# A change to a kernel

A Trainium2 kernel in raw Bass. Each change is traced through the code before it is run; then its result is given, and at the end why.

## The inputs

From the reference program:

~~~python
kernel_name = 'mk_adj_preln_d2_adj_r2_8cb5dd'
_drawn_inputs = setup_inputs
def setup_inputs(seed: int=0):
    np.random.seed(seed)
    _w = jnp.asarray
    def _rec_inputs():
        import jax
        import jax.numpy as jnp
        _gk = jax.random.key(seed)
        x = -9.806e-05 + 1 * jax.random.normal(jax.random.fold_in(_gk, 1), (4096, 64), jnp.float32)
        _a = jax.random.bernoulli(jax.random.fold_in(_gk, 2), 0.00390625, (4096, 4096))
        _a = jnp.logical_or(_a, jnp.swapaxes(_a, -1, -2))
        _a = jnp.logical_or(_a, jnp.eye(4096, dtype=bool))
        adj = _a.astype(jnp.int32)
        return (x, adj)
    x, adj = _rec_inputs()
    def _L0_gnn_setup():
        import jax, jax.numpy as jnp
        import numpy as np
        ALPHA = 0.2
        NEG_BIG = -9000000000000000.0
        key = jax.random.key(seed)
        k1, k2, k3, k4, k5 = jax.random.split(key, 5)
        N, M, F_in, F_out = (4096, 4096, 64, 64)
        item_embs = jax.random.normal(k1, (N, F_in), dtype=jnp.float32)
        entity_embs = jax.random.normal(k2, (M, F_in), dtype=jnp.float32)
        adj = jax.random.randint(k3, (N, M), 0, 2, dtype=jnp.int32)
        W = jax.random.normal(k4, (F_in, F_out), dtype=jnp.float32)
        a = jax.random.normal(k5, (2 * F_out, 1), dtype=jnp.float32)
        return {'item_embs': item_embs, 'entity_embs': entity_embs, 'adj': adj, 'W': W, 'a': a}
    _L0_gnn_all = _L0_gnn_setup()
    _L0_gnn_in = {k: v for k, v in _L0_gnn_all.items() if k in ('entity_embs', 'W', 'a')}
    del _L0_gnn_all
    def _L1_gnn_setup():
        import jax, jax.numpy as jnp
        import numpy as np
        N = 8192
        D = 64
        key = jax.random.key(seed)
        k1, k2, k3 = jax.random.split(key, 3)
        x = jax.random.normal(k1, (N, D), dtype=jnp.float32)
        adj_mat = jax.random.randint(k2, (N, N), 0, 2, dtype=jnp.int32)
        U = jax.random.normal(k3, (D, D), dtype=jnp.float32)
        return {'x': x, 'adj_mat': adj_mat, 'U': U}
    _L1_gnn_all = _L1_gnn_setup()
    _L1_gnn_in = {k: v for k, v in _L1_gnn_all.items() if k in ('U',)}
    del _L1_gnn_all
    return {'x': x, 'adj': adj, 'L0_gnn_entity_embs': _L0_gnn_in['entity_embs'], 'L0_gnn_W': _L0_gnn_in['W'], 'L0_gnn_a': _L0_gnn_in['a'], 'L1_gnn_U': _L1_gnn_in['U']}
def setup_inputs(seed=0):
    import zlib
    import numpy as np
    out = dict(_drawn_inputs(seed))
    spreads = {}
    factors = {}
    for name, (base, spread) in spreads.items():
        noise = np.random.default_rng([zlib.crc32(name.encode()), seed]).standard_normal(out[name].shape)
        drawn = base * np.exp(spread * noise) if base else spread * noise
        out[name] = jnp.asarray(drawn.astype(out[name].dtype))
    for name, factor in factors.items():
        out[name] = (out[name] * factor).astype(out[name].dtype)
    return out
~~~

## The kernel

This version passes the check below. Parts that the changes do not touch are left out, as marked.

~~~python
# ... lines 1 to 4 stand in the diff
    fp32, fp16, bf16, fp8 = mybir.dt.float32, mybir.dt.float16, mybir.dt.bfloat16, mybir.dt.float8e4
    uint8 = mybir.dt.uint8
    ALU = mybir.AluOpType
    ACT = mybir.ActivationFunctionType
    AX = mybir.AxisListType
    P = 128
    N, D = x.shape
    M = V.shape[0]
    NC = M // P
    R = 125
    NB = 33
# ... lines 16 to 19 left out
    H2SCALE = 4096.0
    BIG = float(2 ** 26)
    ROUND = 1.5 * 2 ** 23 * 8
# ... lines 23 to 28 stand in the diff
    PARTS = 4
    def first_row(b):
# ... lines 31 to 40 stand in the diff
    v_view = V.rearrange("(c p) d -> p c d", p=P)
    x_short = bass.AP(tensor=x.tensor, offset=x.offset, ap=[[D, P], [(R - 1) * D, SHORT], [1, D]])
    ctx = ExitStack()
    with ctx:
# ... lines 45 to 48 left out
        def sem(name):
            return ctx.enter_context(nc.semaphore(name))
        adj_sb = sb("adj_sb", [P, NB, M], fp8)
        t_row = sb("t_row", [P, M])
        arena = sb("arena", [P, 4, 1024])
        junk = sb("junk", [P, HALF], uint8)
        v_sb = sb("v_sb", [P, NC, D])
        bi = sb("bi", [P, BI_SLOTS, 8, R], bf16)
        x_sb = sb("x_sb", [P, NB, D])
        g_sb = sb("g_sb", [P, NB, D])
        scratch = sb("scratch", [P, 1000])
        buf_a = sb("buf_a", [P, 8, D])
        buf_b = sb("buf_b", [P, 8, D])
        turn = sb("turn", [P, 8, 32])
        ident = sb("ident", [P, P])
# ... lines 64 to 70 left out
        ones32 = sb("ones32", [P, 32])
        ones16 = sb("ones16", [P, 32], bf16)
        sel4 = sb("sel4", [P, 4])
# ... lines 74 to 82 left out
        stat_a = sb("stat_a", [P, NB])
        stat_b = sb("stat_b", [P, NB])
        stat_c = sb("stat_c", [P, NB])
        minus_half = sb("minus_half", [P, NB])
        g_max = sb("g_max", [P, 2, NB])
        empty = sb("empty", [P, NB])
        s08 = sb("s08", [P, NB])
        neg_t = sb("neg_t", [P, 8])
        low_t = sb("low_t", [P, 8])
        r1_hi = sb("r1_hi", [P, 8], bf16)
        den8 = sb("den8", [P, 8])
# ... lines 94 to 99 stand in the diff
        h2 = g_sb[:, :, :].rearrange("p b d -> p (b d)").bitcast(fp16).rearrange("p (b d) -> p b d", d=2 * D)
        a_all = buf_a[0:D, 0:2, :]
        w_times_a = buf_a[0:D, 2:4, :]
        w_sb = buf_a[0:D, 4, :]
        u_sb = buf_b[0:D, 0:2, :].rearrange("p h d -> p (h d)")
        mean_w = buf_b[:, 2:4, :].rearrange("p h d -> p (h d)")
        q = [ps(f"q{i}", [P, 2, 512]) for i in range(Q_SLOTS)]
        att = ps("att", [P, 512])
        den = ps("den", [P, 512])
# ... lines 109 to 115 stand in the diff
        wa_product, wa_summed, wa_repeated = sem("wa_product"), sem("wa_summed"), sem("wa_repeated")
        wa_rows, wa_rows_copied = sem("wa_rows"), sem("wa_rows_copied")
        v_weighted_pool, v_weighted_dve, t_summed = sem("v_weighted_pool"), sem("v_weighted_dve"), sem("t_summed")
        t_hi_done, t_split, t_scaled, t_min_done = sem("t_hi_done"), sem("t_split"), sem("t_scaled"), sem("t_min_done")
        t_min_turned, t_low_done, shift_one_done = sem("t_min_turned"), sem("t_low_done"), sem("shift_one_done")
        t_slack_done = sem("t_slack_done")
        shift_made, shift_done, t_made = sem("shift_made"), sem("shift_done"), sem("t_made")
        t_copied_act, t_copied_dve = sem("t_copied_act"), sem("t_copied_dve")
        v_summed, vmean_done = sem("v_summed"), sem("vmean_done")
        relued, seeded = sem("relued"), sem("seeded")
        u_turned, u_copied = sem("u_turned"), sem("u_copied")
        sum1_done, mean1_done, centred, squared = sem("sum1_done"), sem("mean1_done"), sem("centred"), sem("squared")
        squares_summed, var1_done, rstd1_done = sem("squares_summed"), sem("var1_done"), sem("rstd1_done")
        h1_done, x_lowered = sem("h1_done"), sem("x_lowered")
        h1_weighted, s_done = sem("h1_weighted"), sem("s_done")
        guarded, neg_t_done, low_t_done, r1_done = sem("guarded"), sem("neg_t_done"), sem("low_t_done"), sem("r1_done")
        r1_rounded, r1_hi_done, r1_ready, guard_joined = (sem("r1_rounded"), sem("r1_hi_done"), sem("r1_ready"),
                                                         sem("guard_joined"))
        shifts_turned, bi_made, a_made, a_copied = sem("shifts_turned"), sem("bi_made"), sem("a_made"), sem("a_copied")
        masked, summed, exped, weighed = sem("masked"), sem("summed"), sem("exped"), sem("weighed")
        att_copied, den_copied, natural = sem("att_copied"), sem("den_copied"), sem("natural")
        ev_done, g_done = sem("ev_done"), sem("g_done")
        den_done, rden_done, hp_done, hpg_done = sem("den_done"), sem("rden_done"), sem("hp_done"), sem("hpg_done")
        ex_done, pos_done, x1_done = sem("ex_done"), sem("pos_done"), sem("x1_done")
        sum2_done, mean2_done, cen2_done, sq2_done = sem("sum2_done"), sem("mean2_done"), sem("cen2_done"), sem("sq2_done")
        squares2_summed, var2_done, rstd2_done = sem("squares2_summed"), sem("var2_done"), sem("rstd2_done")
        h2_done, hi_done, lo_done = sem("h2_done"), sem("hi_done"), sem("lo_done")
        counted, deg_copied, deg_natural, rdeg_done = sem("counted"), sem("deg_copied"), sem("deg_natural"), sem("rdeg_done")
        gathered, agg_copied, product_done = sem("gathered"), sem("agg_copied"), sem("product_done")
        scaled, fin_done = sem("scaled"), sem("fin_done")
# ... lines 146 to 163 stand in the diff
        CENTRE_0, SQUARED_0, VARIANCE_0, SCALED_0 = 2, 4, 6, 9
        MEAN_V, REDUCE_V, TURN_U, COPY_U = 2, 8, 7, 10
        def guards_at(i, c):
            if i + 1 >= NI:
                return []
            first, last = GROUPS[i + 1]
            pieces = [(b, h) for b in range(first, last) for h in range(2)]
            n = len(pieces)
            return [pieces[k] for k in range(n) if k * 26 // n == c]
        def width(n):
# ... lines 174 to 178 left out
        def deg_t(k):
            return arena[:, k, 0:500]
        def agg_t(n):
            return t_row[:, n % 8 * 512:n % 8 * 512 + width(n)]
        @block.sync
        def _(sp):
            sp.dma_start(w_sb, W[:, :]).then_inc(wa_in, 16)
            sp.dma_start(x_sb[:, 0:SHORT, :], x_short).then_inc(x_in, 16)
            sp.dma_start(x_sb[0:R, SHORT:NB, :], x[EDGE:N, :].rearrange("(k p) d -> p k d", p=R)).then_inc(x_in, 16)
            for h in range(2):
                sp.dma_start(u_sb[:, h * D:(h + 1) * D], U[:, :]).then_inc(u_in, 16)
            for n, (b0, b1) in enumerate(CHUNKS):
                rows = rows_of(b0)
                sp.wait_ge(fin_done, n + 1)
                sp.dma_start(out[first_row(b0):first_row(b0) + (b1 - b0) * rows, :].rearrange("(k p) d -> p k d", p=rows),
                             x_sb[0:rows, b0:b1, :]).then_inc(out_stored, 16)
# ... lines 195 to 201 stand in the diff
            nc.gpsimd.affine_select(out=ident[:, :], in_=ident[:, :], compare_op=ALU.not_equal, fill=1.0,
                                    base=0, pattern=[[-1, P]], channel_multiplier=1).then_inc(consts, 1)
            nc.gpsimd.memset(minus_half[:, :], -0.5).then_inc(consts, 1)
# ... lines 205 to 210 stand in the diff
                pool.wait_ge(wa_rows_copied, 2)
                if k == 0:
                    pool.wait_ge(consts, 6)
                else:
                    pool.wait_ge(v_weighted_pool, 1)
                nc.gpsimd.tensor_tensor(v_wa[:, chunks, :], v_sb[:, chunks, :],
                                        wa_row[:, 1:2, :].to_broadcast([P, NC // PARTS, D]), ALU.mult).then_inc(v_weighted_pool, 1)
# ... lines 218 to 224 stand in the diff
                if i == 0:
                    pool.wait_ge(v_weighted_pool, 2)
                elif i == 1:
                    pool.wait_ge(h1_weighted, 1)
                else:
                    pool.wait_ge(h1_weighted, i)
                pool.wait_ge(var1_done, i + 1)
                nc.gpsimd.tensor_tensor(stat_c[0:R, b0:b1], stat_b[0:R, b0:b1], minus_half[0:R, b0:b1], ALU.pow)\
                    .then_inc(rstd1_done, 1)
            def weigh_h(i):
                b0, b1 = GROUPS[i]
                nb = b1 - b0
                if i == 0:
                    pool.wait_ge(rstd1_done, 1)
                elif i == 1:
                    pool.wait_ge(g_done, 1)
# ... lines 241 to 243 left out
                nc.gpsimd.tensor_tensor(buf_a[0:R, 0:nb, :], g_sb[0:R, b0:b1, :], wa_row[0:R, 0:1, :].to_broadcast([R, nb, D]),
                                        ALU.mult).then_inc(h1_weighted, 1)
            def base(i):
# ... lines 247 to 249 left out
                pool.wait_ge(h1_weighted, i + 1)
                pool.wait_ge(rstd1_done, min(i + 2, NI))
# ... lines 252 to 254 left out
                nc.gpsimd.tensor_tensor(buf_b[0:R, 0:nb, :], wide(empty[0:R, b0:b1], nb),
                                        vmean[0:R, :].unsqueeze(1).to_broadcast([R, nb, D]), ALU.mult).then_inc(ev_done, 1)
                pool.wait_ge(ev_done, i + 1)
                nc.gpsimd.tensor_tensor(g_sb[0:R, b0:b1, :], g_sb[0:R, b0:b1, :], buf_b[0:R, 0:nb, :], ALU.add)\
                    .then_inc(g_done, 1)
            def close(i):
                b0, b1 = GROUPS[i]
                nb = b1 - b0
                pool.wait_ge(g_done, min(i + 2, NI))
                if i == NI - 1:
                    pool.wait_ge(lo_done, i)
                pool.wait_ge(hp_done, i + 1)
                nc.gpsimd.tensor_tensor(buf_a[0:R, 0:nb, :], buf_a[0:R, 0:nb, :], g_sb[0:R, b0:b1, :], ALU.add)\
# ... lines 268 to 270 left out
                nc.gpsimd.tensor_tensor(buf_a[0:R, 0:nb, :], x_sb[0:R, b0:b1, :], wide(stat_a[0:R, b0:b1], nb), ALU.subtract)\
# ... lines 272 to 276 left out
                pool.wait_ge(rstd2_done, i + 1)
                pool.wait_ge(hi_done, i + 1)
                nc.gpsimd.tensor_tensor(h2[0:R, b0:b1, D:2 * D], buf_a[0:R, 0:nb, :], h2[0:R, b0:b1, 0:D], ALU.subtract)\
# ... lines 280 to 300 stand in the diff
            weigh_h(3)
            power(4)
# ... lines 303 to 309 left out
        def _(act):
            act.dma_start(a_all.rearrange("p h d -> p (h d)"), a.rearrange("m o -> (m o)").partition_broadcast(D))\
                .then_inc(wa_in, 16)
# ... lines 313 to 321 stand in the diff
                    .then_inc(wa_repeated, 1)
            def square1(i):
                b0, b1 = GROUPS[i]
# ... lines 325 to 331 left out
                nc.scalar.activation(scratch[0:R, 0:(b1 - b0) * D], g_sb[0:R, b0:b1, :].rearrange("p b d -> p (b d)"), ACT.Square)\
                    .then_inc(squared, 1)
            def lower(i):
                b0, b1 = GROUPS[i]
                act.wait_ge(centred, i + 1)
                nc.scalar.activation(x_sb[0:R, b0:b1, :], x_sb[0:R, b0:b1, :], ACT.Copy, bias=-1.0).then_inc(x_lowered, 1)
            act.wait_ge(wa_rows, 1)
            for h in range(2):
                nc.scalar.activation(wa_row[:, h, :], att[:, h * D:(h + 1) * D], ACT.Copy, scale=(1.0 - SLOPE, 1.0)[h])\
                    .then_inc(wa_rows_copied, 1)
            act.wait_ge(t_summed, PARTS)
            nc.scalar.activation(b_col[:, :], t_col[:, :], ACT.Copy, scale=1.0 - SLOPE).then_inc(t_scaled, 1)
            nc.scalar.activation(t02[:, :], t_col[:, :], ACT.Copy, scale=SLOPE).then_inc(t_scaled, 1)
            nc.scalar.activation(minus_b[:, :], t_col[:, :], ACT.Copy, scale=SLOPE - 1.0).then_inc(t_scaled, 1)
# ... lines 346 to 349 left out
                nc.scalar.activation(t_row[:, g * 512:(g + 1) * 512], banks[g], ACT.Identity, bias=shift[:, 0:1])\
                    .then_inc(t_copied_act, 1)
# ... lines 352 to 378 stand in the diff
                act.wait_ge(g_done, min(i + 2, NI))
                nc.scalar.activation(buf_b[0:R, 0:nb, :], buf_a[0:R, 0:nb, :], ACT.Exp).then_inc(ex_done, 1)
            def square2(i):
                nb = GROUPS[i][1] - GROUPS[i][0]
                act.wait_ge(cen2_done, i + 1)
                nc.scalar.activation(buf_b[0:R, 0:nb, :], buf_a[0:R, 0:nb, :], ACT.Square).then_inc(sq2_done, 1)
            def high(i):
                b0, b1 = GROUPS[i]
                act.wait_ge(h2_done, i + 1)
# ... lines 388 to 394 stand in the diff
                    return
                act.wait_ge(summed, sums_to(n + 1))
                nc.scalar.activation(e_part(n % E_SLOTS, nb), e_part(n % E_SLOTS, nb), ACT.Exp, bias=t02[:, c:c + 1])\
                    .then_inc(exped, 1)
            def relu(n):
                i, c = TILES[n]
                nb = GROUPS[i][1] - GROUPS[i][0]
                act.wait_ge(a_copied, i + 1)
                if n == FIRST_ON_ACT:
                    act.wait_ge(seeded, 1)
                else:
                    act.wait_ge(exped, n - 1)
# ... lines 407 to 412 stand in the diff
                    if c == COPY_ATT:
                        copy_att(i - 1)
# ... lines 415 to 420 left out
                if i == 0:
# ... lines 422 to 424 left out
                    if c == COPY_U:
                        act.wait_ge(u_turned, 1)
                        nc.scalar.activation(uu[:, :], z[:, 0, 0:D], ACT.Copy, scale=1.0 / H2SCALE).then_inc(u_copied, 1)
# ... lines 428 to 439 left out
            def copy_counts(k):
                act.wait_ge(counted, k + 1)
                rows, columns = (32, R - 1) if len(COUNTS[k]) == 1 else (P, 4 * R)
                nc.scalar.activation(deg_t(k)[0:rows, 0:columns], count_banks[k][0:rows, 0:columns], ACT.Copy)\
                    .then_inc(deg_copied, 1)
            act.wait_ge(weighed, NC * NI)
# ... lines 446 to 451 left out
            for n in range(len(CHUNKS)):
                act.wait_ge(gathered, n + 1)
                if n >= 8:
                    act.wait_ge(product_done, n - 7)
# ... lines 456 to 462 stand in the diff
            for k in range(4):
                nc.vector.memset(sel4[32 * k:32 * k + 1, k:k + 1], 1.0).then_inc(sel_made, 1)
            dve.wait_ge(wa_in, 32)
            nc.vector.tensor_tensor(w_times_a, a_all, w_sb.unsqueeze(1).to_broadcast([D, 2, D]), ALU.mult)\
                .then_inc(wa_product, 1)
            dve.wait_ge(wa_product, 1)
            nc.vector.tensor_reduce(wa_sb[:, :], w_times_a, AX.X, ALU.add).then_inc(wa_summed, 1)
            dve.wait_ge(consts, 2)
            nc.vector.tensor_scalar(turn[0:R, :, 0:29], ident[0:R, 96:R].unsqueeze(1).to_broadcast([R, 8, 29]), BIG, None, ALU.mult)\
                .then_inc(consts_dve, 1)
            for s in range(BI_SLOTS):
                nc.vector.tensor_scalar(bi[0:96, s, :, :], ident[0:96, 0:R].unsqueeze(1).to_broadcast([96, 8, R]), BIG, None, ALU.mult)\
                    .then_inc(consts_dve, 1)
            def centre(i):
                b0, b1 = GROUPS[i]
                mean, part_x = stat_a[0:R, b0:b1], x_sb[0:R, b0:b1, :]
                nc.vector.tensor_reduce(mean, part_x, AX.X, ALU.add).then_inc(sum1_done, 1)
                dve.wait_ge(sum1_done, i + 1)
                nc.vector.tensor_scalar(mean, mean, 1.0 / D, None, ALU.mult).then_inc(mean1_done, 1)
                dve.wait_ge(mean1_done, i + 1)
                nc.vector.tensor_tensor(g_sb[0:R, b0:b1, :], part_x, wide(mean, b1 - b0), ALU.subtract).then_inc(centred, 1)
            def variance(i):
# ... lines 485 to 490 left out
                nc.vector.tensor_scalar(var, var, 1.0 / D, EPS, ALU.mult, ALU.add).then_inc(var1_done, 1)
# ... lines 492 to 525 left out
            nc.vector.tensor_scalar(t_slack[:, :], t_low[:, :], -float(M) * (1.0 - SLACK), None, ALU.mult).then_inc(t_slack_done, 1)
            dve.wait_ge(t_slack_done, 1)
            nc.vector.scalar_tensor_tensor(out=shift_one[:, :], in0=t_low[:, :], scalar=-float(M) * (1.0 + SLACK), in1=t_slack[:, :],
                                           op0=ALU.mult, op1=ALU.max).then_inc(shift_one_done, 1)
# ... lines 530 to 532 left out
            nc.vector.tensor_scalar(shift[:, :], z[:, 1, 0:1], 1.0, None, ALU.add).then_inc(shift_done, 1)
            variance(0)
            dve.wait_ge(shift_done, 1)
            for g in range(1, NG, 2):
                dve.wait_ge(t_made, g + 1)
                nc.vector.tensor_scalar(t_row[:, g * 512:(g + 1) * 512], banks[g], shift[:, 0:1], None, ALU.add)\
                    .then_inc(t_copied_dve, 1)
                if g == 3:
                    scale(0)
# ... lines 542 to 548 stand in the diff
                    dve.wait_ge(adj_in[b], 16)
                order = b * 2 + h
                if order >= 1:
                    dve.wait_ge(guarded, order)
                nc.vector.tensor_tensor_reduce(out=junk[0:R, :], in0=adj_bytes[0:R, b, half], in1=t_row[0:R, half], scale=1.0 / ONE,
                                               scalar=0.0, op0=ALU.mult, op1=ALU.max, accum_out=g_max[0:R, h, b:b + 1])\
                    .then_inc(guarded, 1)
            def sum_s(i):
                b0, b1 = GROUPS[i]
                dve.wait_ge(h1_weighted, i + 1)
                nc.vector.tensor_reduce(s08[0:R, b0:b1], buf_a[0:R, 0:b1 - b0, :], AX.X, ALU.add).then_inc(s_done, 1)
            def row_shifts(i):
                b0, b1 = GROUPS[i]
# ... lines 562 to 566 left out
                nc.vector.tensor_scalar(neg_t[0:R, 0:nb], top, -1.0, shift[0:R, 0:1], ALU.mult, ALU.add).then_inc(neg_t_done, 1)
# ... lines 568 to 570 left out
                nc.vector.scalar_tensor_tensor(out=low_t[0:R, 0:nb], in0=neg_t[0:R, 0:nb], scalar=SLOPE, in1=s08[0:R, b0:b1],
                                               op0=ALU.mult, op1=ALU.add).then_inc(low_t_done, 1)
# ... lines 573 to 577 left out
                whole = turn[0:R, 0:nb, 30:31].rearrange("p b o -> p (b o)")
                nc.vector.tensor_scalar(whole, neg_t[0:R, 0:nb], ROUND, ROUND, ALU.add, ALU.subtract).then_inc(r1_rounded, 1)
# ... lines 580 to 582 left out
                nc.vector.tensor_tensor(turn[0:R, 0:nb, 31:32].rearrange("p b o -> p (b o)"), whole, r1_hi[0:R, 0:nb], ALU.subtract)\
                    .then_inc(r1_ready, 1)
            def scores(n, nb, i, c):
# ... lines 586 to 588 left out
                    dve.wait_ge(t_scaled, 3)
                if n >= E_SLOTS:
# ... lines 591 to 627 stand in the diff
                part_x = x_sb[0:R, b0:b1, :]
                dve.wait_ge(hpg_done, i + 1)
                dve.wait_ge(x_lowered, i + 1)
                nc.vector.scalar_tensor_tensor(out=part_x, in0=buf_a[0:R, 0:nb, :], scalar=0.0, in1=part_x,
                                               op0=ALU.max, op1=ALU.add).then_inc(pos_done, 1)
                dve.wait_ge(ex_done, i + 1)
                dve.wait_ge(pos_done, i + 1)
                nc.vector.scalar_tensor_tensor(out=part_x, in0=buf_b[0:R, 0:nb, :], scalar=1.0, in1=part_x,
                                               op0=ALU.min, op1=ALU.add).then_inc(x1_done, 1)
                dve.wait_ge(x1_done, i + 1)
                nc.vector.tensor_reduce(stat_b[0:R, b0:b1], part_x, AX.X, ALU.add).then_inc(sum2_done, 1)
                dve.wait_ge(sum2_done, i + 1)
                nc.vector.tensor_scalar(stat_a[0:R, b0:b1], stat_b[0:R, b0:b1], 1.0 / D, None, ALU.mult).then_inc(mean2_done, 1)
            def spread(i):
                b0, b1 = GROUPS[i]
                var = stat_b[0:R, b0:b1]
                dve.wait_ge(sq2_done, i + 1)
                nc.vector.tensor_reduce(var, buf_b[0:R, 0:b1 - b0, :], AX.X, ALU.add).then_inc(squares2_summed, 1)
                dve.wait_ge(squares2_summed, i + 1)
                nc.vector.tensor_scalar(var, var, H2SCALE ** -2 / D, EPS * H2SCALE ** -2, ALU.mult, ALU.add).then_inc(var2_done, 1)
            def scale2(i):
                b0, b1 = GROUPS[i]
                part_a = buf_a[0:R, 0:b1 - b0, :]
                dve.wait_ge(rstd2_done, i + 1)
# ... lines 652 to 659 stand in the diff
                    guard(b, h)
                if not ON_ACT[n]:
                    scores(n, GROUPS[i][1] - GROUPS[i][0], i, c)
# ... lines 663 to 710 left out
            for n, (b0, b1) in enumerate(CHUNKS):
# ... lines 712 to 715 left out
                nc.vector.tensor_tensor(buf_a[0:rows, 0:nb, :], z[0:rows, n % 2, 0:nb * D].rearrange("p (k d) -> p k d", d=D),
                                        rdeg[0:rows, b0:b1].unsqueeze(2).to_broadcast([rows, nb, D]), ALU.mult).then_inc(scaled, 1)
                dve.wait_ge(scaled, n + 1)
                nc.vector.scalar_tensor_tensor(out=x_sb[0:rows, b0:b1, :], in0=buf_a[0:rows, 0:nb, :], scalar=0.0,
                                               in1=x_sb[0:rows, b0:b1, :], op0=ALU.max, op1=ALU.add).then_inc(fin_done, 1)
        @block.tensor
        def _(pe):
            def turn_over(out_ap, in_ap, rows):
                return nc.tensor.transpose(out_ap, in_ap, ident[0:rows, 0:rows])
            pe.wait_ge(consts, 6)
            pe.wait_ge(sel_made, 5)
            pe.wait_ge(wa_repeated, 2)
            for h in range(2):
                last = nc.tensor.matmul(att[:, h * D:(h + 1) * D], wa_rep[:, h, :], ident[0:D, 0:D], start=True, stop=True)
            last.then_inc(wa_rows, 1)
# ... lines 731 to 737 stand in the diff
                    nc.tensor.matmul(z[:, 1, 0:1], mean_w[0:1, :], shift_one[:, :], start=True, stop=True).then_inc(shift_made, 1)
                if banks[g] is banks[4]:
# ... lines 740 to 742 left out
                for c in range(g * G, g * G + G):
                    to = banks[g][:, c % G * P:(c % G + 1) * P]
                    nc.tensor.matmul(to, t_hi[:, c:c + 1].to_broadcast([P, P]), ident16[:, :], start=True, stop=False)
                    last = nc.tensor.matmul(to, t_lo[:, c:c + 1].to_broadcast([P, P]), ident16[:, :], start=False, stop=True)
                last.then_inc(t_made, 1)
            def mean_v(k):
                if k == 0:
                    pe.wait_ge(a_copied, 1)
                    pe.wait_ge(bi_made, 1)
                last = nc.tensor.matmul(z[:, 1, :], mean_w, v_sb[:, 8 * k:8 * k + 8, :].rearrange("p c d -> p (c d)"),
                                        start=(k == 0), stop=(k == 3))
                if k == 3:
                    last.then_inc(v_summed, 1)
            def turn_u():
                pe.wait_ge(u_in, 32)
                turn_over(z[:, 0, 0:D], u_sb, D).then_inc(u_turned, 1)
            def turn_shifts(i):
                pe.wait_ge(r1_ready, i + 1)
                pe.wait_ge(a_copied, max(i, 1))
                if i == 1:
                    pe.wait_ge(vmean_done, 1)
# ... lines 764 to 772 stand in the diff
                pe.wait_ge(s_done, i + 1)
                if i == 0:
                    pe.wait_ge(t_copied_act, NG // 2)
                    pe.wait_ge(t_copied_dve, NG // 2)
# ... lines 777 to 793 stand in the diff
                if ON_ACT[n]:
# ... lines 795 to 805 stand in the diff
                e = arena[:, n % E_SLOTS, :]
                pe.wait_ge(exped, n + 1)
                if c == 0 and i >= 1:
# ... lines 809 to 840 stand in the diff
            for n, (i, c) in enumerate(TILES):
                mask(n, i, c)
                if n >= 2:
                    attend(n - 2, *TILES[n - 2])
# ... lines 845 to 858 left out
            def count(k):
                pe.wait_ge(exped, len(TILES))
                for b in range(NB):
                    for quarter, n in enumerate(COUNTS[k]):
                        first = first_row(CHUNKS[n][0])
                        last = nc.tensor.matmul(count_banks[k][32 * quarter:32 * quarter + 32, 0:width(n)], ones16[0:rows_of(b), :],
                                                adj_sb[0:rows_of(b), b, first:first + width(n)], start=(b == 0), stop=(b == NB - 1))
                last.then_inc(counted, 1)
# ... lines 867 to 877 left out
            def gather(n):
                first = first_row(CHUNKS[n][0])
# ... lines 880 to 883 left out
                for b in range(NB):
# ... lines 885 to 889 left out
                    last = nc.tensor.matmul(gather_banks[n % 6][:, 0:width(n)], h2[0:rows, b, :],
                                            adj_sb[0:rows, b, first:first + width(n)], start=(b == 0), stop=(b == NB - 1))
                last.then_inc(gathered, 1)
            def product(n):
# ... lines 894 to 902 left out
                for k in range(b1 - b0):
                    last = nc.tensor.matmul(z[0:rows, n % 2, k * D:(k + 1) * D], agg_t(n)[:, k * rows:(k + 1) * rows], uu[:, :],
# ... lines 905 to 929 left out
    for i, (shape, dtype) in enumerate(_OUTS):
# ... lines 931 to 935 left out
~~~

## The check

Each version is built for the chip and then run in the instruction-level simulator with its race detector on. The run must end, and the outputs must be finite and agree with the reference within bounds. A version can fail by a data race, a semaphore race, a deadlock, NaN or inf, wrong values, a read of memory that it has not written, or a refusal by the build. The simulator fills memory that was never written with NaN and refuses most reads of bytes that still belong to an earlier tile.

## Change 1, to the kernel above

~~~diff
--- before.py
+++ after.py
@@ -1,4 +1,5 @@
 from contextlib import ExitStack
+import numpy as np
 import concourse.bass as bass
 from concourse import mybir
 def graph_layers_kernel(nc: bass.Bass, x, adj, V, W, a, U, out):
@@ -23,6 +24,8 @@
     HALF = M // 2
     SLACK = 2.0 ** -10
     ONE = 56.0
+    FOUR_ONES = float(np.array([0x38383838], dtype=np.uint32).view(np.float32)[0])
+    ONES_FIRST = 9
     E_SLOTS, Q_SLOTS, BI_SLOTS = 3, 2, 2
     G = 4
     NG = NC // G
@@ -31,10 +34,10 @@
         return b * (R - 1) if b <= SHORT else EDGE + (b - SHORT) * R
     def rows_of(b):
         return R - 1 if b < SHORT else R
-    GROUPS = [(0, 1)] + [(1 + 8 * i, 9 + 8 * i) for i in range(4)]
+    GROUPS = [(0, 4), (4, 9)] + [(9 + 8 * i, 17 + 8 * i) for i in range(3)]
     NI = len(GROUPS)
     TILES = [(i, c) for i in range(NI) for c in range(NC)]
-    ON_ACT = [GROUPS[i][1] - GROUPS[i][0] > 1 and c % 2 == 1 for i, c in TILES]
+    ON_ACT = [c % 2 == 1 for i, c in TILES]
     FIRST_ON_ACT = ON_ACT.index(True)
     CHUNKS = [(4 * i, 4 * i + 4) for i in range(7)] + [(28, 29), (29, 33)]
     LN_PARTS = [(0, 1), (1, 9), (9, 17), (17, 25), (25, 33)]
@@ -94,6 +97,7 @@
         rden8 = sb("rden8", [P, 8])
         rdeg = sb("rdeg", [P, NB])
         adj_bytes = adj_sb[:, :, :].rearrange("p b m -> p (b m)").bitcast(uint8).rearrange("p (b m) -> p b m", m=M)
+        adj_words = adj_sb[:, :, :].rearrange("p b m -> p (b m)").bitcast(fp32).rearrange("p (b m) -> p b m", m=M // 4)
         a_row = arena[:, 3, 0:1000]
         v_wa = arena[:, 0:2, :].rearrange("p s c -> p (s c)").rearrange("p (c d) -> p c d", d=D)
         wa_rep = scratch[0:D, 0:2 * P].rearrange("p (h c) -> p h c", h=2)
@@ -109,7 +113,7 @@
         z = ps("z", [P, 2, 512])
         banks = [q[0][:, 0, :], q[0][:, 1, :], q[1][:, 0, :], q[1][:, 1, :], att[:, :], den[:, :], z[:, 0, :], z[:, 1, :]]
         adj_in = [sem(f"adj_in{b}") for b in range(NB)]
-        ones_in, wa_in, u_in, out_stored = sem("ones_in"), sem("wa_in"), sem("u_in"), sem("out_stored")
+        ones_set, wa_in, u_in, out_stored = sem("ones_set"), sem("wa_in"), sem("u_in"), sem("out_stored")
         v_in = [sem(f"v_in{i}") for i in range(PARTS)]
         x_in = sem("x_in")
         consts, consts_dve, sel_made = sem("consts"), sem("consts_dve"), sem("sel_made")
@@ -146,18 +150,29 @@
         block = ctx.enter_context(nc.Block())
         def wide(col, n, d=D):
             return col.unsqueeze(2).to_broadcast([R, n, d])
-        def halves(nb):
-            return [(0, 0, nb)] if nb == 1 else [(0, 0, nb // 2), (1, nb // 2, nb // 2)]
         def part(tensor, nb):
-            return tensor[:, 0, 0:R] if nb == 1 else tensor[:, :, 0:nb // 2 * R]
+            return tensor[:, :, 0:4 * R] if nb == 8 else tensor[:, :, :].rearrange("p h c -> p (h c)")[:, 0:nb * R]
+        def block_parts(nb, k):
+            if nb == 8:
+                return [(k // 4, k % 4 * R, 0, R)]
+            start, cut = k * R, 512 - k * R
+            if cut >= R:
+                return [(0, start, 0, R)]
+            return [(0, start, 0, cut), (1, 0, cut, R)]
+        def e_part(slot, nb):
+            e = arena[:, slot, 0:nb * R]
+            return e.rearrange("p (h c) -> p h c", h=2) if nb == 8 else e
+        def a_part(nb):
+            return a_row[:, 0:nb * R].rearrange("p (h c) -> p h c", h=2) if nb == 8 else a_row[:, 0:nb * R]
+        def first_half(nb):
+            return (nb + 1) // 2
+        def quarters(nb):
+            return {4: [(0, 1), (1, 1), (2, 1), (3, 1)], 5: [(0, 2), (2, 1), (3, 1), (4, 1)],
+                    8: [(0, 2), (2, 2), (4, 2), (6, 2)]}[nb]
         def sums_to(n):
             return n - sum(ON_ACT[:n])
         def relus_to(n):
             return sum(ON_ACT[:n])
-        def e_part(slot, nb):
-            return arena[:, slot, 0:R] if nb == 1 else arena[:, slot, 0:nb * R].rearrange("p (h c) -> p h c", h=2)
-        def a_part(nb):
-            return a_row[:, 0:R] if nb == 1 else a_row[:, 0:nb * R].rearrange("p (h c) -> p h c", h=2)
         COPY_ATT, NATURAL, NORMALISE, EXP_HP, ELU, SQUARE, SPREAD, SCALE, HIGH = 1, 3, 5, 7, 8, 11, 13, 15, 17
         SUM_S, RANGE, TURN_R, COPY_R, ROWS = 21, 26, 28, 28, 30
         CENTRE, SQUARED, VARIANCE, SCALED = 19, 20, 22, 25
@@ -195,7 +210,20 @@
             sp.wait_ge(out_stored, 16 * len(CHUNKS))
         @block.gpsimd
         def _(pool):
+            def set_ones(b):
+                if b == 0:
+                    pool.wait_ge(consts, 6)
+                elif b == ONES_FIRST:
+                    pool.wait_ge(h1_weighted, 1)
+                elif b in (13, 21):
+                    pool.wait_ge(g_done, {13: 1, 21: 2}[b])
+                elif b == 29:
+                    pool.wait_ge(rstd1_done, 4)
+                else:
+                    pool.wait_ge(ones_set, b)
+                nc.gpsimd.memset(adj_words[96:P, b, :], FOUR_ONES).then_inc(ones_set, 1)
             def load(b):
+                pool.wait_ge(ones_set, b + 1)
                 nc.gpsimd.dma_start(adj_sb[0:R, b, :], adj[first_row(b):first_row(b) + R, :]).then_inc(adj_in[b], 16)
             nc.gpsimd.memset(ident[:, :], 0.0).then_inc(consts, 1)
             pool.wait_ge(consts, 1)
@@ -205,6 +233,9 @@
             nc.gpsimd.memset(mean_w, 1.0 / M).then_inc(consts, 1)
             nc.gpsimd.memset(ones32[:, :], 1.0).then_inc(consts, 1)
             nc.gpsimd.memset(ones16[:, :], 1.0).then_inc(consts, 1)
+            for b in range(ONES_FIRST):
+                set_ones(b)
+            pool.wait_ge(ones_set, ONES_FIRST)
             for k in (0, 2):
                 chunks = slice(k * NC // PARTS, (k + 1) * NC // PARTS)
                 pool.wait_ge(v_in[k], 16)
@@ -218,7 +249,7 @@
             for k in (1, 3):
                 pool.wait_ge(v_in[k], 16)
             pool.wait_ge(x_in, 32)
-            for b in range(4):
+            for b in range(ONES_FIRST):
                 load(b)
             def power(i):
                 b0, b1 = GROUPS[i]
@@ -280,21 +311,25 @@
                     .then_inc(lo_done, 1)
             power(0)
             weigh_h(0)
-            for b in range(4, 13):
+            for b in range(ONES_FIRST, 13):
+                set_ones(b)
                 load(b)
             power(1)
             base(0)
             for b in range(13, 21):
+                set_ones(b)
                 load(b)
             weigh_h(1)
             power(2)
             base(1)
             for b in range(21, 29):
+                set_ones(b)
                 load(b)
             close(0)
             weigh_h(2)
             power(3)
             for b in range(29, NB):
+                set_ones(b)
                 load(b)
             base(2)
             close(1)
@@ -313,9 +348,6 @@
             for i in range(PARTS):
                 chunks = slice(i * NC // PARTS, (i + 1) * NC // PARTS)
                 act.dma_start(v_sb[:, chunks, :], v_view[:, chunks, :]).then_inc(v_in[i], 16)
-            act.wait_ge(consts_dve, 1)
-            act.dma_start(adj_bytes[R:P, :, :].rearrange("p b (h m) -> p (b h) m", h=2),
-                          junk[0:P - R, :].unsqueeze(1).to_broadcast([P - R, 2 * NB, HALF])).then_inc(ones_in, 16)
             act.wait_ge(wa_summed, 1)
             for h in range(2):
                 nc.scalar.activation(wa_rep[:, h, :], wa_sb[:, h:h + 1].to_broadcast([D, P]), ACT.Copy)\
@@ -352,27 +384,24 @@
             lower(0)
             def copy_shifts(i):
                 nb = GROUPS[i][1] - GROUPS[i][0]
+                to = bi[96:P, i % BI_SLOTS, 0:nb, :]
+                to = to.rearrange("p (h b) c -> p h (b c)", h=2) if nb == 8 else to.rearrange("p b c -> p (b c)")
                 act.wait_ge(shifts_turned, i + 1)
-                if nb == 1:
-                    nc.scalar.activation(bi[96:P, i % BI_SLOTS, 0, :], z[96:P, 0, 0:R], ACT.Copy).then_inc(bi_made, 1)
-                else:
-                    nc.scalar.activation(bi[96:P, i % BI_SLOTS, :, :].rearrange("p (h b) c -> p h (b c)", h=2),
-                                         z[96:P, :, 0:4 * R], ACT.Copy).then_inc(bi_made, 1)
+                nc.scalar.activation(to, part(z, nb)[96:P], ACT.Copy).then_inc(bi_made, 1)
             def copy_rows(i):
                 nb = GROUPS[i][1] - GROUPS[i][0]
                 act.wait_ge(a_made, i + 1)
                 if i >= 1:
                     act.wait_ge(summed, sums_to(NC * i))
-                if i >= 2:
                     act.wait_ge(relued, relus_to(NC * i))
                 nc.scalar.activation(a_part(nb), part(z, nb), ACT.Copy, scale=-1.0).then_inc(a_copied, 1)
             def copy_att(i):
                 nb = GROUPS[i][1] - GROUPS[i][0]
                 act.wait_ge(weighed, NC * (i + 1))
-                if nb == 1:
-                    nc.scalar.activation(scratch[0:D, 0:R], att[0:D, 0:R], ACT.Copy).then_inc(att_copied, 1)
-                else:
-                    nc.scalar.activation(scratch[:, 0:4 * R], att[:, 0:4 * R], ACT.Copy).then_inc(att_copied, 1)
+                both = nb // 2 * R
+                if nb % 2:
+                    nc.scalar.activation(scratch[0:D, both:both + R], att[0:D, both:both + R], ACT.Copy)
+                nc.scalar.activation(scratch[:, 0:both], att[:, 0:both], ACT.Copy).then_inc(att_copied, 1)
             def exp_hp(i):
                 nb = GROUPS[i][1] - GROUPS[i][0]
                 act.wait_ge(hpg_done, i + 1)
@@ -388,7 +417,8 @@
                 nc.scalar.activation(h2[0:R, b0:b1, 0:D], buf_a[0:R, 0:b1 - b0, :], ACT.Copy).then_inc(hi_done, 1)
             def exponentials(n, nb, c):
                 if ON_ACT[n]:
-                    act.wait_ge(weighed, n - E_SLOTS + 1)
+                    if n >= E_SLOTS:
+                        act.wait_ge(weighed, n - E_SLOTS + 1)
                     act.wait_ge(masked, n + 1)
                     nc.scalar.activation(e_part(n % E_SLOTS, nb), part(q[1], nb), ACT.Exp, bias=t_col[:, c:c + 1])\
                         .then_inc(exped, 1)
@@ -407,6 +437,7 @@
                 nc.scalar.activation(part(q[1], nb), a_part(nb), ACT.Relu, bias=minus_b[:, c:c + 1]).then_inc(relued, 1)
             copy_rows(0)
             copy_shifts(0)
+            relu(FIRST_ON_ACT)
             for n, (i, c) in enumerate(TILES):
                 exponentials(n, GROUPS[i][1] - GROUPS[i][0], c)
                 if i >= 1:
@@ -456,7 +487,6 @@
                 nc.scalar.activation(agg_t(n), gather_banks[n % 6][:, 0:width(n)], ACT.Copy).then_inc(agg_copied, 1)
         @block.vector
         def _(dve):
-            nc.vector.memset(junk[:, :], int(ONE)).then_inc(consts_dve, 1)
             nc.vector.memset(turn[:, :, 29:30], -BIG).then_inc(consts_dve, 1)
             nc.vector.memset(sel4[:, :], 0.0).then_inc(sel_made, 1)
             dve.wait_ge(sel_made, 1)
@@ -542,7 +572,6 @@
             def guard(b, h):
                 half = slice(h * HALF, (h + 1) * HALF)
                 if b == 0 and h == 0:
-                    dve.wait_ge(ones_in, 16)
                     dve.wait_ge(t_copied_act, NG // 2)
                     dve.wait_ge(t_copied_dve, NG // 2)
                 if h == 0:
@@ -591,37 +620,38 @@
                     dve.wait_ge(weighed, n - E_SLOTS + 1)
                 dve.wait_ge(masked, n + 1)
                 nc.vector.scalar_tensor_tensor(out=e_part(n % E_SLOTS, nb), in0=a_part(nb), scalar=b_col[:, c:c + 1],
-                                               in1=part(q[0 if nb > 1 else n % Q_SLOTS], nb), op0=ALU.max, op1=ALU.add).then_inc(summed, 1)
+                                               in1=part(q[0], nb), op0=ALU.max, op1=ALU.add).then_inc(summed, 1)
             def copy_den(i):
                 nb = GROUPS[i][1] - GROUPS[i][0]
                 dve.wait_ge(weighed, NC * (i + 1))
-                if nb == 1:
-                    nc.vector.tensor_copy(scratch[0:32, 500:500 + R], den[0:32, 0:R]).then_inc(den_copied, 1)
-                else:
-                    nc.vector.tensor_copy(scratch[:, 500:500 + 2 * R], den[:, 0:2 * R]).then_inc(den_copied, 1)
+                if nb == 5:
+                    nc.vector.tensor_copy(scratch[0:32, 500 + R:500 + 2 * R], den[0:32, R:2 * R])
+                width = 2 * R if nb == 8 else R
+                nc.vector.tensor_copy(scratch[:, 500:500 + width], den[:, 0:width]).then_inc(den_copied, 1)
             def normalise(i):
                 b0, b1 = GROUPS[i]
                 nb = b1 - b0
                 dve.wait_ge(natural, i + 1)
-                if nb == 1:
-                    nc.vector.tensor_tensor(den8[0:R, 0:1], z[0:R, 1, 0:1], empty[0:R, b0:b1], ALU.add).then_inc(den_done, 1)
-                else:
+                if nb == 8:
                     nc.vector.tensor_tensor(den8[0:R, :].rearrange("p (g k) -> p g k", k=2),
                                             z[0:R, 1, 0:8].rearrange("p (k g) -> p g k", k=2),
                                             empty[0:R, b0:b1].rearrange("p (g k) -> p g k", k=2), ALU.add).then_inc(den_done, 1)
+                else:
+                    nc.vector.tensor_tensor(den8[0:R, 0:nb], z[0:R, 1, 0:nb], empty[0:R, b0:b1], ALU.add).then_inc(den_done, 1)
                 dve.wait_ge(den_done, i + 1)
                 nc.vector.reciprocal(rden8[0:R, 0:nb], den8[0:R, 0:nb]).then_inc(rden_done, 1)
                 dve.wait_ge(rden_done, i + 1)
                 if i >= 1:
                     dve.wait_ge(lo_done, i)
-                if nb == 1:
-                    nc.vector.tensor_tensor(buf_a[0:R, 0, :], z[0:R, 0, 0:D], rden8[0:R, 0:1].to_broadcast([R, D]), ALU.mult)\
-                        .then_inc(hp_done, 1)
-                else:
-                    nc.vector.tensor_tensor(buf_a[0:R, :, :].rearrange("p (h k) d -> p h k d", h=2),
-                                            z[0:R, 0, :].rearrange("p (k h d) -> p h k d", k=4, h=2),
-                                            rden8[0:R, :].rearrange("p (h k) -> p h k", h=2).unsqueeze(3).to_broadcast([R, 2, 4, D]),
-                                            ALU.mult).then_inc(hp_done, 1)
+                half, both = first_half(nb), nb // 2
+                if nb % 2:
+                    nc.vector.tensor_tensor(buf_a[0:R, both, :], z[0:R, 0, both * P:both * P + D],
+                                            rden8[0:R, both:both + 1].to_broadcast([R, D]), ALU.mult)
+                for h in range(2):
+                    last = nc.vector.tensor_tensor(buf_a[0:R, h * half:h * half + both, :],
+                                                   z[0:R, 0, 0:both * P].rearrange("p (k h d) -> p h k d", h=2, d=D)[:, h],
+                                                   rden8[0:R, h * half:h * half + both].unsqueeze(2).to_broadcast([R, both, D]), ALU.mult)
+                last.then_inc(hp_done, 1)
             def elu(i):
                 b0, b1 = GROUPS[i]
                 nb = b1 - b0
@@ -652,8 +682,9 @@
                 nc.vector.scalar_tensor_tensor(out=part_a, in0=part_a, scalar=0.0, in1=wide(stat_c[0:R, b0:b1], b1 - b0),
                                                op0=ALU.max, op1=ALU.mult).then_inc(h2_done, 1)
             sum_s(0)
-            guard(0, 0)
-            guard(0, 1)
+            for b in range(*GROUPS[0]):
+                for h in range(2):
+                    guard(b, h)
             row_shifts(0)
             for n, (i, c) in enumerate(TILES):
                 for b, h in guards_at(i, c):
@@ -731,7 +762,7 @@
             pe.wait_ge(t_min_done, 1)
             turn_over(z[0:1, 0, 0:P], t_min[:, :], P).then_inc(t_min_turned, 1)
             pe.wait_ge(t_split, 1)
-            pe.wait_ge(consts_dve, 2 + 1 + BI_SLOTS + 1)
+            pe.wait_ge(consts_dve, 1 + 1 + BI_SLOTS + 1)
             for g in range(NG):
                 if g == 2:
                     pe.wait_ge(shift_one_done, 1)
@@ -764,9 +795,11 @@
                     pe.wait_ge(u_copied, 1)
                 if i >= 2:
                     pe.wait_ge(hp_done, i - 1)
-                for k in range(GROUPS[i][1] - GROUPS[i][0]):
-                    last = nc.tensor.matmul(z[96:P, k // 4, k % 4 * R:(k % 4 + 1) * R], turn[0:R, k, :], ident[0:R, 0:R],
-                                            start=True, stop=True)
+                nb = GROUPS[i][1] - GROUPS[i][0]
+                for k in range(nb):
+                    for bank, start, c0, c1 in block_parts(nb, k):
+                        last = nc.tensor.matmul(z[96:P, bank, start:start + c1 - c0], turn[0:R, k, :], ident[0:R, c0:c1],
+                                                start=True, stop=True)
                 last.then_inc(shifts_turned, 1)
             def rows(i):
                 b0, b1 = GROUPS[i]
@@ -777,17 +810,15 @@
                 else:
                     pe.wait_ge(bi_made, i + 1)
                 for k in range(b1 - b0):
-                    last = nc.tensor.matmul(z[:, k // 4, k % 4 * R:(k % 4 + 1) * R], s08[0:R, b0 + k:b0 + k + 1].to_broadcast([R, P]),
-                                            ident[0:R, 0:R], start=True, stop=True)
+                    for bank, start, c0, c1 in block_parts(b1 - b0, k):
+                        last = nc.tensor.matmul(z[:, bank, start:start + c1 - c0], s08[0:R, b0 + k:b0 + k + 1].to_broadcast([R, P]),
+                                                ident[0:R, c0:c1], start=True, stop=True)
                 last.then_inc(a_made, 1)
             def mask(n, i, c):
                 b0, b1 = GROUPS[i]
-                if n == 0:
-                    pe.wait_ge(ones_in, 16)
                 if c == 0:
                     pe.wait_ge(bi_made, i + 1)
                 if n == FIRST_ON_ACT - 1:
-                    pe.wait_ge(summed, n)
                     for h in range(2):
                         last = nc.tensor.matmul(q[1][:, h, :], adj_sb[:, 0, 0:P], adj_sb[:, 0, 0:512], start=True, stop=True)
                     last.then_inc(seeded, 1)
@@ -795,11 +826,12 @@
                     pe.wait_ge(relued, relus_to(n + 1))
                 elif n >= Q_SLOTS:
                     pe.wait_ge(summed, sums_to(n - Q_SLOTS + 1))
-                to = q[1] if ON_ACT[n] else q[0] if b1 - b0 > 1 else q[n % Q_SLOTS]
+                to = q[1] if ON_ACT[n] else q[0]
                 for k in range(b1 - b0):
-                    last = nc.tensor.matmul(to[:, k // 4, k % 4 * R:(k % 4 + 1) * R],
-                                            adj_sb[:, b0 + k, c * P:(c + 1) * P], bi[:, i % BI_SLOTS, k, :],
-                                            start=not ON_ACT[n], stop=True, skip_group_check=ON_ACT[n])
+                    for bank, start, c0, c1 in block_parts(b1 - b0, k):
+                        last = nc.tensor.matmul(to[:, bank, start:start + c1 - c0],
+                                                adj_sb[:, b0 + k, c * P:(c + 1) * P], bi[:, i % BI_SLOTS, k, c0:c1],
+                                                start=not ON_ACT[n], stop=True, skip_group_check=ON_ACT[n])
                 last.then_inc(masked, 1)
             def attend(n, i, c):
                 nb = GROUPS[i][1] - GROUPS[i][0]
@@ -809,32 +841,36 @@
                     pe.wait_ge(att_copied, i)
                     pe.wait_ge(den_copied, i)
                 first, final = c == 0, c == NC - 1
-                if nb == 1:
-                    nc.tensor.matmul(att[0:D, 0:R], v_sb[:, c, :], e[:, 0:R], start=first, stop=final)
-                    last = nc.tensor.matmul(den[0:32, 0:R], ones32[:, :], e[:, 0:R], start=first, stop=final)
-                else:
-                    for h in range(2):
-                        nc.tensor.matmul(att[h * D:(h + 1) * D, 0:4 * R], v_sb[:, c, :], e[:, h * 4 * R:(h + 1) * 4 * R],
-                                         start=first, stop=final)
-                    for k in range(4):
-                        last = nc.tensor.matmul(den[32 * k:32 * k + 32, 0:2 * R], ones32[:, :], e[:, k * 2 * R:(k + 1) * 2 * R],
-                                                start=first, stop=final)
+                half = first_half(nb)
+                for h, (k0, k1) in enumerate(((0, half), (half, nb))):
+                    nc.tensor.matmul(att[h * D:(h + 1) * D, 0:(k1 - k0) * R], v_sb[:, c, :], e[:, k0 * R:k1 * R],
+                                     start=first, stop=final)
+                for k, (k0, count) in enumerate(quarters(nb)):
+                    last = nc.tensor.matmul(den[32 * k:32 * k + 32, 0:count * R], ones32[:, :], e[:, k0 * R:(k0 + count) * R],
+                                            start=first, stop=final)
                 last.then_inc(weighed, 1)
             def to_natural(i):
                 nb = GROUPS[i][1] - GROUPS[i][0]
                 pe.wait_ge(att_copied, i + 1)
                 pe.wait_ge(den_copied, i + 1)
                 pe.wait_ge(a_copied, min(i + 2, NI))
-                if nb == 1:
-                    nc.tensor.matmul(z[0:R, 0, 0:D], scratch[0:D, 0:R], ident[0:D, 0:D], start=True, stop=True)
-                    last = nc.tensor.matmul(z[0:R, 1, 0:1], scratch[0:32, 500:500 + R], sel4[0:32, 0:1], start=True, stop=True)
-                else:
-                    for k in range(4):
-                        nc.tensor.matmul(z[0:R, 0, k * P:(k + 1) * P], scratch[:, k * R:(k + 1) * R], ident[:, :],
-                                         start=True, stop=True)
+                both = nb // 2
+                for k in range(both):
+                    nc.tensor.matmul(z[0:R, 0, k * P:(k + 1) * P], scratch[:, k * R:(k + 1) * R], ident[:, :], start=True, stop=True)
+                if nb % 2:
+                    nc.tensor.matmul(z[0:R, 0, both * P:both * P + D], scratch[0:D, both * R:(both + 1) * R], ident[0:D, 0:D],
+                                     start=True, stop=True)
+                if nb == 8:
                     for k in range(2):
                         last = nc.tensor.matmul(z[0:R, 1, k * 4:k * 4 + 4], scratch[:, 500 + k * R:500 + (k + 1) * R], sel4[:, :],
                                                 start=True, stop=True)
+                elif nb == 5:
+                    for k in range(2):
+                        nc.tensor.matmul(z[0:R, 1, k:k + 1], scratch[0:32, 500 + k * R:500 + (k + 1) * R], sel4[0:32, 0:1],
+                                         start=True, stop=True)
+                    last = nc.tensor.matmul(z[0:R, 1, 2:5], scratch[:, 500:500 + R], sel4[:, 1:4], start=True, stop=True)
+                else:
+                    last = nc.tensor.matmul(z[0:R, 1, 0:4], scratch[:, 500:500 + R], sel4[:, :], start=True, stop=True)
                 last.then_inc(natural, 1)
             rows(0)
             turn_shifts(0)
~~~

### Trace

1. The hunks, in order:
- numpy import; `FOUR_ONES` (0x38383838 as fp32) and `ONES_FIRST = 9`.
- `GROUPS` becomes (0,4), (4,9), (9,17), (17,25), (25,33); `ON_ACT` is now every odd c; `FIRST_ON_ACT` moves from 33 to 1.
- `adj_words`, an fp32 view of `adj_sb`; `ones_in` becomes `ones_set`.
- Helpers `part`, `block_parts`, `e_part`, `a_part`, `first_half`, `quarters`.
- Pool: `set_ones(b)` memsets partitions 96:128 of block b; `load(b)` waits for it; loads 0..8 go out early.
- ACT: the broadcast DMA from `junk` is removed; `copy_shifts`, `copy_rows`, `copy_att`, `exponentials` are reworked; a `relu(FIRST_ON_ACT)` precedes the loop.
- DVE: the `junk` memset and the `ones_in` wait are removed; `scores`, `copy_den`, `normalise` and the opening guards are reworked.
- PE: `consts_dve` threshold 6 becomes 5 (in its formula); shifts, rows and masks are split by `block_parts`; `attend` and `to_natural` are generalised.

2. Ones rows. `M // 4` = 1024 words per block, so `adj_words[96:P, b, :]` covers all 4096 bytes. Byte 0x38 is 56, equal to `ONE`. Can the load race the memset on partitions 96..124? `pool.wait_ge(ones_set, b + 1)` stands before the DMA, so the memset lands first and rows 125..127 keep the ones. Counts: `consts` reaches 6 (ident twice, minus_half, mean_w, ones32, ones16), which b = 0 waits for. b = 9 waits `h1_weighted` 1 after `weigh_h(0)`; b = 13 waits `g_done` 1 after `base(0)`; b = 21 waits 2 after `base(1)`; b = 29 waits `rstd1_done` 4 after `power(3)`. Each producer is already issued, so no cycle comes from these waits.

3. PE reads partitions 125..127 without `ones_in`. Is that ordered? The chain is memset, `ones_set`, DMA, `adj_in[b]`, the guard on DVE, row shifts, `r1_ready`, the transposed shifts, then `bi_made`. `pe.wait_ge(bi_made, i + 1)` at c = 0 closes it, and it precedes the seed matmul at n = 0 as well.

4. `consts_dve`. With the junk memset gone, the printed contributions are the -BIG memset (1), turn (1) and two bi slots (2). The threshold is 1+1+2+1 = 5, and both the old formula and the old sum dropped by exactly one, so the unseen contributor is unchanged.

5. Column packing. nb = 4: k = 3 starts at 375 with cut = 137, so it fits; 500 columns of bank 0. nb = 5: k = 4 starts at 500 with cut = 12, giving (0,500,0,12) and (1,0,12,125), which is 12 + 113 = 125 columns. The flat view 0:625 reads 512 of bank 0 and 113 of bank 1, matching. No matmul crosses a 2 KiB bank. nb = 8 keeps two runs of 500.

6. Seeding for n = 1. `FIRST_ON_ACT - 1` = 0, so mask(0) writes both whole banks of q[1] with start=True after `rows(0)` waited for all t_row copies out of those banks. ACT waits `seeded` 1 before its relu write, and mask(1) waits `relued` 1, then adds with start=False. The Trainium skill's PSUM page says ScalarE writes do not change the has_written bits, so the seeded bits make the matmul accumulate. Where later relus are issued is left out; the relu wait `exped, n - 1` fits an issue two tiles ahead, which would make the extra call the missing first one.

7. Attention layout. nb = 4: half = 2, so att rows 0:64 hold blocks 0,1 and rows 64:128 hold blocks 2,3 in columns 0:250. nb = 5: half = 3, with blocks 0,1,2 and 3,4; column group 250:375 exists only in rows 0:64, and `copy_att` copies it separately. nb = 8: half = 4. Den for nb = 5: quarter 0 holds blocks 0,1 and the others hold 2, 3, 4. `to_natural` writes z bank 1 columns 0,1 from rows 0:32, then 2:5 through `sel4[:, 1:4]`. The denominators end in block order.

8. Natural layout of att. For pair k, `z[0:R, 0, k * P:(k + 1) * P]` is the transpose of 128 rows. Its first 64 columns are h = 0, block k; its last 64 are h = 1, block half + k. So bank 0 is laid out as (k h d).

9. How does `normalise` read it? The operand is `z[0:R, 0, 0:both * P].rearrange("p (k h d) -> p k h d", h=2, d=D)[:, h]`. The integer index on z drops the bank axis, so the source is [125, both*128] and the rearranged view is [125, both, 2, 64] with axes p, k, h, d. In `[:, h]` the colon takes p and the integer h takes the second axis, which is k. The h axis stays. The result is [125, 2, 64] for any `both`.

10. Group 0 by hand (nb = 4, both = 2, half = 2). Output `buf_a[0:R, 0:2, :]` is [125,2,64], and the shapes happen to agree. For h = 0 the source is k = 0 with h' = 0,1, which is blocks 0 and 2, while the destination is blocks 0 and 1 and the rden8 columns are 0:2. Block 1 receives block 2's sums over block 1's denominator. For h = 1 blocks 1 and 3 go to 2 and 3. Wrong values for blocks 1 and 2. nb = 5 also has both = 2, with shapes agreeing and contents crossed.

11. Group 2 by hand (nb = 8, both = 4, half = 4). Output `buf_a[0:R, 0:4, :]` is [125,4,64] and `rden8[0:R, 0:4]` broadcasts to [125,4,64]. The z operand starts as [125,4,2,64] and `[:, 0]` gives [125,2,64]. The instruction has 256 elements per partition for its output and second input against 128 for its first. Nothing in the line broadcasts the missing factor. An elementwise `tensor_tensor` with operands of unequal element counts per partition cannot be formed meaningfully. The program is unrolled in Python, so this call is reached while instructions are being built, before the simulator could compare the crossed blocks of group 0.

12. Remaining places. The uncounted copies in `copy_att` and `copy_den` precede a counted one on the same in-order engine and write disjoint bytes. `copy_rows(1)` waits summed 16 and relued 16, both reachable. `LN_PARTS` keeps its old bounds; no printed function uses it. None of these comes ahead of step 11.

13. Weighing. The index error in `normalise` is certain. It permutes blocks in groups of 4 and 5, and in the groups of 8 makes a [125,2,64] operand face [125,4,64] ones. The shape mismatch is met while the kernel is built, so a refusal is forecast first. If the builder let it through, the crossed blocks would give wrong values.

Verdict before the run: the build refuses it (chance of passing: 4 in 100).

### Result

The version passed the check. It also gave the right result on a Trainium2 chip.

## Why change 1 passed

A near version failed with a data race:

~~~text
RaceCondition: Serialization hazard (Pool instruction with Q7 core 6 writing SBUF partitions 96-111 then Pool instruction with Q7 core 0 writing SBUF partitions 96-111): the earlier instruction is Pool instruction #11 and engine Pool is only synchronized with Pool instructions through #5 when the current instruction issues; two Q7 cores both reading, or both writing, the same 16 SBUF partitions at the same time can corrupt data and hang the Pool engine (seen on trn2 hardware). Make the Pool engine wait for the earlier instruction's completion before it issues the current one.
Earlier instruction:
[cut]
~~~

From that version to this one:

~~~diff
--- before.py
+++ after.py
@@ -212,4 +212,14 @@
         def _(pool):
             def set_ones(b):
+                if b == 0:
+                    pool.wait_ge(consts, 6)
+                elif b == ONES_FIRST:
+                    pool.wait_ge(h1_weighted, 1)
+                elif b in (13, 21):
+                    pool.wait_ge(g_done, {13: 1, 21: 2}[b])
+                elif b == 29:
+                    pool.wait_ge(rstd1_done, 4)
+                else:
+                    pool.wait_ge(ones_set, b)
                 nc.gpsimd.memset(adj_words[96:P, b, :], FOUR_ONES).then_inc(ones_set, 1)
             def load(b):
@@ -226,4 +236,5 @@
             for b in range(ONES_FIRST):
                 set_ones(b)
+            pool.wait_ge(ones_set, ONES_FIRST)
             for k in (0, 2):
                 chunks = slice(k * NC // PARTS, (k + 1) * NC // PARTS)
@@ -672,6 +683,7 @@
                                                op0=ALU.max, op1=ALU.mult).then_inc(h2_done, 1)
             sum_s(0)
-            guard(0, 0)
-            guard(0, 1)
+            for b in range(*GROUPS[0]):
+                for h in range(2):
+                    guard(b, h)
             row_shifts(0)
             for n, (i, c) in enumerate(TILES):
~~~

The easiest place to break is `memset(adj_words[96:P, b, :], FOUR_ONES)` on Pool. The message gives the deciding rule: two Q7 cores must not write the same 16 partitions unless Pool waits for the earlier instruction. Cores count from the operand's start partition, so core 0 writes partitions 96-111 here, while in a memset over all 128 partitions core 6 does.

The near version had no wait before the memset. Pool was synchronized only through #5 when a core 0 write followed #11, a core 6 write. The pair is likely the last constant memset, `ones16`, and `set_ones(0)`.

`pool.wait_ge(consts, 6)` now closes that switch. `h1_weighted` 1, `g_done` 1 and 2, and `rstd1_done` 4 close the switches at blocks 9, 13, 21 and 29. Each is the count of the Pool instruction just before. Back to start 0, `pool.wait_ge(ones_set, ONES_FIRST)` and the wait in `load(b)` protect the next instruction.

The near version also guarded only block 0 of group 0, though `guards_at` serves only later groups. Blocks 1 to 3 would likely have had no `g_max`; not run, since the race stopped it first.

The trace in hindsight. The forecast was wrong. Steps 9 to 11 failed: they took `[:, h]` on the z view in `normalise` to select k, and built a refusal and crossed blocks on that. The pass rules both out: `[:, h]` must select the half, giving [125, both, 64]. The removed expression was a check at hand: its output and `rden8` were both [R, 2, 4, D], so its z view had to put h before k. With h first, the layout of step 8 is read correctly, and neither fault is in the passing version.

Step 2 was incomplete. It tested the waits of `set_ones` only for cycles and for the order of memset against DMA. It never asked why a memset starting at partition 96 waits on the preceding Pool instruction. The GPSIMD page states that consecutive Pool instructions are no barrier between cores, which makes the change of start partition the place to examine.

To carry over. When a change adds Pool instructions whose operand starts at another partition than their neighbours', check that Pool waits for the earlier instruction's completion at each switch, in both directions, where the partitions overlap.
